# A change to a kernel

A Trainium2 kernel in raw Bass. Each change is traced through the code before it is run; then its result is given, and at the end why.

## The inputs

From the reference program:

~~~python
kernel_name = 'mk_decoder_postln_d1_seqx_r4_a7d312'
~~~

The reference program's inputs, by name, type and shape:

~~~text
x: float32 [16, 128, 256]
ctx_1024: float32 [16, 128, 256]
L0_attn_A: float32 [64, 64]
L0_attn_Bw: float32 [64, 256]
L0_attn_Bb: float32 [64]
L0_attn_Cw: float32 [256, 64]
L0_attn_Cb: float32 [256]
L0_attn_Dw: float32 [256, 256]
L0_attn_Db: float32 [256]
L0_attn_W_ih: float32 [384, 256]
L0_attn_b_ih: float32 [384]
L0_attn_W_hh: float32 [384, 128]
L0_attn_b_hh: float32 [384]
L0_attn_proj_w: float32 [256, 128]
L0_attn_proj_b: float32 [256]
L0_attn_gate_w: float32 [2, 256]
L0_attn_gate_b: float32 [2]
L0_xattn_Wq: float32 [256, 256]
L0_xattn_Wk: float32 [256, 256]
L0_xattn_Wv: float32 [256, 256]
L0_ffn_gate_w: float32 [256, 8]
L0_ffn_gate_b: float32 [8]
L0_ffn_w1: float32 [8, 256, 1024]
L0_ffn_b1: float32 [8, 1024]
L0_ffn_w2: float32 [8, 1024, 256]
L0_ffn_b2: float32 [8, 256]
~~~

## The kernel

This version passes the check below. Parts that the changes do not touch are left out, as marked.

~~~python
from contextlib import ExitStack
import concourse.bass as bass
from concourse import mybir
F32 = mybir.dt.float32
U32 = mybir.dt.uint32
F16 = mybir.dt.float16
BF16 = mybir.dt.bfloat16
ALU = mybir.AluOpType
ACT = mybir.ActivationFunctionType
AX = mybir.AxisListType
B, N, D = 16, 128, 256
SSM, RNN = 64, 128
FF, E = 1024, 8
S = B * N
# ... lines 15 to 21 left out
HD = D // P
# ... lines 23 to 45 left out
def mk_decoder_kernel(nc, xtok, xT, ctxT, consts, AbE, BwT, CwE, DwT, W_ihT, b_rows, bsel, iota, W_hhT, projT,
# ... lines 47 to 49 left out
    with ExitStack() as ctx:
# ... lines 51 to 211 left out
        bank = [ctx.enter_context(nc.psum_tensor(f"bank{i}", [P, 512], F32)) for i in range(8)]
        RZ = bank[0:2]
        NS = bank[2:4]
        FB = bank[4]
        QB = bank[5]
        TB = bank[6]
        SC = bank[7]
        NW = 2 * ST * B
        names = ("w_hh w_k w_v w_rec w_fin w_att w_late w_in w_sel pz_ready c_load ctx_load0 ctx_load1 ctx_load2 ctx_load3 xin0 xin1 xfin0 xfin1 xres0 xres1 "
# ... lines 221 to 224 left out
                 "q_ready qmul_ready qr_ready qh_ready ql_ready sc_ready ret_ready rh_ready rl_ready pv_ready res_ready back_ready "
                 "stat2 var2 eps2 neg2 rstd2 shift2 lg_ready x2_ready rt ract rmm "
# ... lines 227 to 235 left out
        def v_bank(b):
            return TB if b < V_EARLY else (QB, SC)[b % 2]
# ... lines 238 to 245 left out
        def halves(bk):
            return bk[:, 0:2 * (P + E)].rearrange("p (h c) -> p h c", h=2)[:, :, 0:P]
# ... lines 248 to 253 left out
        def _(sp):
# ... lines 255 to 291 left out
            def store_x2(c):
                sp.wait_ge(q["x2_ready"], 2 * c + 3)
# ... lines 294 to 325 left out
        def _(pool):
# ... lines 327 to 345 left out
            def rstd_2(c):
                rstd(q["var2"], q["eps2"], rs2[:], None, q["rstd2"], (ve2[:], mv2[:, :, 1]), c + 1)
# ... lines 348 to 352 left out
            def shift_2(c):
                pool.tensor_tensor(ng2[:], zero[:, 0:2], mv2[:, :, 0], ALU.subtract).then_inc(q["neg2"], 1)
                pool.wait_ge(q["neg2"], c + 1)
                pool.wait_ge(q["rstd2"], c + 1)
# ... lines 357 to 415 left out
                    yield c, min(P, CAP - c * P), slice(e * CT + c, e * CT + c + 1)
            def gather(e):
                if e >= 2:
                    pool.wait_ge(q["xtr_ready"], e - 1)
                for c, m, col in slots(e):
                    pool.indirect_dma_start(
                        xe[e % 2][0:m, c, :], None, x2_d[:, :], bass.IndirectOffsetOnAxis(ap=gix[0:m, col], axis=0),
                        bounds_check=S - 1, oob_is_err=False).then_inc(q[f"xe{e % 2}"], 16)
            def scatter(e):
                pool.wait_ge(q["yt_ready"], 2 * e + 2)
                for c, m, col in slots(e):
                    pool.indirect_dma_start(
                        ybuf[:, :], bass.IndirectOffsetOnAxis(ap=six[0:m, col], axis=0), yt[e % 2][0:m, c, :], None,
                        bounds_check=2 * S - 1, oob_is_err=False).then_inc(q[f"yst{e % 2}"], 16)
            gather(0)
            gather(1)
            pool.wait_ge(q["gix_ready"], 2)
            pool.wait_ge(q["zrow"], 16 * 8)
            for e in range(E):
                if e + 1 < E:
                    norms(e + 1)
                if e + 2 < E:
                    gather(e + 2)
                if e >= 1:
                    scatter(e - 1)
            scatter(E - 1)
            def first_choice(c):
                pool.wait_ge(q["c_w"], c + 1)
                if c >= 2:
                    pool.wait_ge(q["c_b"], 2 * c - 3)
                pool.tensor_tensor(ca[2 * c % 4], yg[c][:, 0, :], x2[:, 2 * c, :], ALU.add).then_inc(q["c_even"], 1)
            def rstd_3(c):
                pool.wait_ge(q["var3"], c + 1)
                pool.tensor_tensor(ng3[:, c, :], zero[:, 0:2], mv3[:, c, :, 0], ALU.subtract).then_inc(q["neg3"], 1)
                pool.tensor_tensor(ve3[:], mv3[:, c, :, 1], epst[:, 0:2], ALU.add).then_inc(q["eps3"], 1)
                pool.wait_ge(q["eps3"], c + 1)
                pool.tensor_tensor(rs3[:, c, :], ve3[:], mhalf[:, 0:2], ALU.pow).then_inc(q["pow3"], 1)
                pool.wait_ge(q["neg3"], c + 1)
                pool.wait_ge(q["pow3"], c + 1)
                pool.tensor_tensor(nm3[:, c, :], ng3[:, c, :], rs3[:, c, :], ALU.mult).then_inc(q["rstd3"], 1)
            first_choice(0)
            for c in range(CHUNKS):
                if c + 1 < CHUNKS:
                    first_choice(c + 1)
                rstd_3(c)
        @block.scalar
        def _(act):
            def rec(g, j, s):
                t = CH * g + ST * j + s
                act.wait_ge(q["rz_ready"], t + 1)
                nc.scalar.activation(od(rzb[:]), RZ[j][:, s * 2 * B:(s + 1) * 2 * B], ACT.Sigmoid).then_inc(q["r_ready"], 1)
                nc.scalar.activation(sgb[:], RZ[j][0:SSM, NW + s * B:NW + (s + 1) * B], ACT.Sigmoid).then_inc(q["sg_ready"], 1)
                act.wait_ge(q["npre_ready"], t + 1)
                nc.scalar.activation(od(nb[:]), od(ub[:]), ACT.Tanh).then_inc(q["n_ready"], 1)
            def gates(n, j):
                act.wait_ge(q["gate_ready"], n + 1)
                for i in range(2):
                    nc.scalar.activation(gxs[:, i:i + 1], RZ[j][:, 3 * P + i:3 * P + i + 1], ACT.Sigmoid, bias=gb[:, i:i + 1]).then_inc(q["gx_ready"], 1)
            def x1T_copy(c, h):
                act.wait_ge(q["x1tr_ready"], c + 1)
                nc.scalar.copy(x1T[:, h, :], TB[:, h * 256:(h + 1) * 256]).then_inc(q["x1T_ready"], 1)
            def x1R_copy(c, first=False):
                act.wait_ge(q["x1T_ready"], 2 * c + 2)
                if not first:
                    act.wait_ge(q["res_ready"], 2 * c)
                nc.scalar.copy(x1R[:], x1T[:]).then_inc(q["x1R_ready"], 1)
            def q_high(c, h):
                act.wait_ge(q["qr_ready"], 2 * c + h + 1)
                nc.scalar.copy(qp[0][:, h, :], qr[:, h, :]).then_inc(q["qh_ready"], 1)
            def norm_1(g):
                act.wait_ge(q["shift1"], g - 1)
                nc.scalar.activation(x1[0][:], s1b[:], ACT.Identity, bias=nm1[:], scale=rs1[:]).then_inc(q["x1_ready"], 1)
# ... lines 488 to 493 stand in the diff
                act.wait_ge(q["ret_ready"], c + 1)
                nc.scalar.copy(rp[0][:], ret[:]).then_inc(q["rh_ready"], 1)
            def w_square(i):
                if i == 0:
                    act.wait_ge(q["w_k"], 16)
                    act.wait_ge(q["w_v"], 16)
                    act.wait_ge(q["w_att"], 16)
                    act.wait_ge(q["csqs"], HD * B)
                else:
                    act.wait_ge(q["wsqs"], i)
                nc.scalar.activation(wsq, (wq, wk, wv)[i][:], ACT.Square, accum_out=sq[:, i:i + 1]).then_inc(q["wsqs"], 1)
            def v_out(b):
                act.wait_ge(q["v_mm"], b + 1)
                nc.scalar.copy(vt[:, b, :], v_bank(b)[:, 0:D]).then_inc(q["v_copy"], 1)
            def c_square(b):
                act.wait_ge(q[f"ctx_load{b // 4}"], 16)
                for h in range(HD):
                    if b > 0:
                        act.wait_ge(q["csqs"], 2 * b - 1 + h)
                    nc.scalar.activation(tm[:, h, 0:N], ctxb[:, h, b * N:(b + 1) * N], ACT.Square,
                                         accum_out=sq[:, 3 + h * B + b:4 + h * B + b]).then_inc(q["csqs"], 1)
            def high(piece):
                i = int(piece[1:])
                if piece[0] == "k":
                    act.wait_ge(q["k_rot"], i + 1)
                    dst, src, k = kp[0][:, i % 2, bass.ts(i // 2, 512)], kT[:, i % 2, bass.ts(i // 2, 512)], 1
                else:
                    act.wait_ge(q["v_copy"], 2 * i + 2)
                    dst, src, k = vp[0][:, 2 * i:2 * i + 2, :], vt[:, 2 * i:2 * i + 2, :], 2
                nc.scalar.activation(dst, src, ACT.Copy, scale=scl[:, k:k + 1]).then_inc(q["kv_hi"], 1)
            def iteration(g):
                for s in range(CH):
                    rec(g, s // ST, s % ST)
                    if s == 1:
                        gates(2 * g - 1, 1)
                    if s == 2:
                        norm_1(g)
                    if s == 5:
                        x1T_copy(g - 1, 0)
# ... lines 533 to 539 stand in the diff
                    if s == 13:
                        x1R_copy(g - 1)
                    if s in (14, 15):
                        norm_2(g - 2, s - 14)
            def early(g, A):
                for s in range(CH):
                    rec(g, s // ST, s % ST)
                    if A and s == 1:
                        gates(2 * g - 1, 1)
                    if A and s == 7:
                        x1T_copy(g - 1, 0)
                        x1T_copy(g - 1, 1)
                    if A and s == 11:
                        x1R_copy(g - 1, True)
                    if s == 13:
                        gates(2 * g, 0)
                    if A and s == 14:
                        q_high(g - 1, 0)
                        q_high(g - 1, 1)
                    if not A:
                        if s in V_FIRST:
                            v_out(V_FIRST.index(s))
                        if 2 <= s < 10:
                            c_square(2 * s - 4)
                            c_square(2 * s - 3)
                        if 10 <= s < 13:
                            w_square(s - 10)
                    else:
                        if s in V_SLOTS:
                            for b in range(2):
                                v_out(V_EARLY + 2 * V_SLOTS.index(s) + b)
                        if s == 1:
                            act.wait_ge(q["scl_done"], 1)
                        for n, piece in enumerate(PIECES):
                            if HI_STEP[n] == s:
                                high(piece)
            act.dma_start(wih[:], W_ihT.rearrange("(h p) r -> p h r", p=P)).then_inc(q["w_in"], 16)
            act.dma_start(bst[:], bsel).then_inc(q["w_sel"], 16)
            act.dma_start(whh[:], W_hhT).then_inc(q["w_hh"], 16)
            act.wait_ge(q["init_v"], INIT_V)
            act.wait_ge(q["init_p"], INIT_P)
            nc.scalar.activation(warm[:], epst[:, 0:1], ACT.Sigmoid)
            early(0, False)
            early(1, True)
            with act.Fori(2, CHUNKS) as g:
                iteration(g)
            gates(TILES - 1, 1)
            ret_high(CHUNKS - 2)
            x1T_copy(CHUNKS - 1, 0)
            x1T_copy(CHUNKS - 1, 1)
            def squares(e, j, i):
                for p in range(4):
                    if p % 2 == 0:
                        act.wait_ge(q[f"w{p // 2 + 1}l{j}"], 16 * i + 16)
                    src = quarter(w1t[j], w2t[j], p)
                    if p > 1 or not (isinstance(e, int) and e == 0):
                        act.wait_ge(q["wsq_ready"], 5 * e + max(p - 1, 0))
                    nc.scalar.activation(wjunk[p % 2].rearrange("p (a b) -> p a b", a=src.shape[1]), src, ACT.Square,
                                         accum_out=wsum2[j][:, p // 2, p % 2:p % 2 + 1]).then_inc(q["wsq_ready"], 1)
                act.wait_ge(q["wsq_ready"], 5 * e + 3)
                nc.scalar.activation(wjunk[0][:, 0:FK], b1t[:, bass.ds(e * FK, FK)], ACT.Square,
                                     accum_out=wsum2[j][:, 0, 2:3]).then_inc(q["wsq_ready"], 1)
            def w_high(e, j, p):
                if p == 0:
                    act.wait_ge(q["wscl_ready"], 4 * e + 1)
                nc.scalar.activation(quarter(w1p[j][0], w2p[j][0], p), quarter(w1t[j], w2t[j], p), ACT.Copy,
                                     scale=wscl[j][:, p // 2:p // 2 + 1]).then_inc(q["w_hi"], 1)
            def exponentials(part, a, b):
                act.wait_ge(q["rt"], RT_EXP[part])
                nc.scalar.activation(pe_[:, a:b, :], pe_[:, a:b, :], ACT.Exp).then_inc(q["ract"], 1)
            exponentials(0, 0, TILES - 4)
            q_high(CHUNKS - 1, 0)
# ... lines 612 to 630 left out
            def expert(i, j):
                e = 2 * i + j
                last = isinstance(e, int) and e == E - 1
# ... lines 634 to 642 left out
                if not (isinstance(e, int) and e >= E - 2):
# ... lines 644 to 672 left out
        def _(pe):
            def mm(out_, lhsT, rhs, start=True, stop=True):
                return nc.tensor.matmul(out_, lhsT, rhs, start=start, stop=stop, skip_group_check=True)
            def in_a(n, j):
                pe.wait_ge(q[f"xin{j}"], 16 * ((n - j) // 2 + 1) if isinstance(n, int) else 8 * n + (16 - 8 * j))
                if not isinstance(n, int) or n >= 2:
# ... lines 679 to 702 left out
                        last = mm((rz + [hn])[i], whp[k][:, i * RNN:(i + 1) * RNN], twice(h), False, False)
                    return last
                if first:
                    pe.wait_ge(q["h2_done"], 1)
                    pe.wait_ge(q["hs_done"], 1)
                    mm(RZ[j][0:SSM, NW:NW + B], at_w[:], hsb[pj][:, ps * B:(ps + 1) * B], False, False)
                    mm(RZ[j][:, 3 * P:3 * P + 16], ones16[:], no[:, 0:16], False, False).then_inc(q["rz_ready"], 1)
                    mm(NS[j][:, NW:NW + 16], ones16[:], no[:, 0:16], False, False).then_inc(q["ns_ready"], 1)
                    return
                pe.wait_ge(q["hs_done"], t + 1)
                mm(RZ[j][0:SSM, NW + s * B:NW + (s + 1) * B], at_w[:], hsb[pj][:, ps * B:(ps + 1) * B], False, False)
                pe.wait_ge(q["h1_done"], t + 1)
                parts(0, od(h1[:]), 2)
                parts(1, od(h1[:]), 2)
                parts(2, od(h1[:]), 2)
                pe.wait_ge(q["h2_done"], t + 1)
                parts(0, h2[:], 1)
                parts(1, h2[:], 1).then_inc(q["rz_ready"], 1)
                parts(2, h2[:], 1).then_inc(q["ns_ready"], 1)
            def fin_a(n, j):
                pe.wait_ge(q[f"xfin{j}"], 16 * ((n - j) // 2 + 1) if isinstance(n, int) else 8 * n + (16 - 8 * j))
                if not isinstance(n, int) or n >= 1:
                    pe.wait_ge(q["fuse_b"], n)
                mm(FB[:, 0:D], hsb[j][:], cwe[:], True, False)
                mm(FB[:, 0:D], xfin_t[j][:, 0, :], dw[:, 0, :], False, False)
            def gate(n, j, h):
                if h == 0:
                    pe.wait_ge(q[f"xfin{j}"], 16 * ((n - j) // 2 + 1) if isinstance(n, int) else 8 * n + (16 - 8 * j))
                last = mm(RZ[j][:, 3 * P:3 * P + 2], xfin_t[j][:, h, :], gw[:, h, :], h == 0, h == 1)
                if h == 1:
                    last.then_inc(q["gate_ready"], 1)
            def gates(n, j):
                for h in range(HD):
                    gate(n, j, h)
            def fin_b(n, j):
                mm(FB[:, 0:D], xfin_t[j][:, 1, :], dw[:, 1, :], False, True)
                mm(FB[:, D:2 * D], ones16[:], bzq[:, RNN:RNN + D], False, False)
                mm(FB[:, D:2 * D], od(hist[j][:]), pw[:], False, True).then_inc(q["fin_ready"], 1)
            def x1_tr(c):
                pe.wait_ge(q["x1_ready"], 2 * c + 2)
                for j in range(2):
                    for h in range(HD):
                        last = mm(TB[:, h * 256 + j * P:h * 256 + (j + 1) * P], x1[j][:, h * P:(h + 1) * P], con("perm"))
                last.then_inc(q["x1tr_ready"], 1)
            def q_proj(c, o):
                if o == 0:
                    pe.wait_ge(q["x1T_ready"], 2 * c + 2)
                for h in range(HD):
                    last = mm((TB, FB)[o][:, 0:256], wq[:, h, o * P:(o + 1) * P], x1T[:, h, :], h == 0, h == 1)
                last.then_inc(q["q_ready"], 1)
            def scores(c, part, drain=False):
                bk = NS[0] if drain else SC
                if part == 0 and not drain:
                    pe.wait_ge(q["x2_ready"], 2 * c + 1)
                    pe.wait_ge(q["lg_ready"], 2 * c + 1)
                if part == 0:
                    pe.wait_ge(q["ql_ready"], 2 * c + 2)
                for b in range(part * B // 2, (part + 1) * B // 2):
                    for i, (x, y, h) in enumerate((x, y, h) for x, y in PAIRS for h in range(HD)):
                        last = mm(bk[:].rearrange("p (c x) -> p c x", c=2)[:, :, b * CH:(b + 1) * CH], kp[x][:, h, b * N:(b + 1) * N],
                                  twice(of_batch(qp[y][:, h, :], b)), i == 0, i == 5)
                if part == 1:
                    last.then_inc(q["sc_ready"], 1)
            def mix(c, part, drain=False):
                bk = (NS[1], RZ[1]) if drain else (QB, SC)
                if part == 0:
                    pe.wait_ge(q["rl_ready"], c + 1)
                for b in range(part * B // 2, (part + 1) * B // 2):
                    for h in range(HD):
                        for i, (x, y) in enumerate(PAIRS):
                            last = mm(bk[h][:].rearrange("p (c j b t) -> p c j b t", c=2, j=2, b=B)[:, :, :, b, :],
                                      vp[x][:, b, h * P:(h + 1) * P], twice(rp[y][:, b, :]), i == 0, i == 2)
# ... lines 775 to 783 stand in the diff
                i, o = u // 2, u % 2
                pe.wait_ge(q[f"ctx_load{i}"], 16)
                if i >= 1:
                    pe.wait_ge(q["k_mul"], 4 * i - 2 + 2 * o)
                for h in range(HD):
                    last = mm((QB, SC)[o][:], wk[:, h, o * P:(o + 1) * P], ctxb[:, h, bass.ts(i, 512)], h == 0, h == 1)
                last.then_inc(q["k_mm"], 1)
            def v_mm(b):
                if b == V_EARLY:
                    pe.wait_ge(q["k_mul"], 14)
                elif b == V_EARLY + 1:
                    pe.wait_ge(q["k_mul"], 16)
                elif b > 0:
                    pe.wait_ge(q["v_copy"], b if b < V_EARLY else b - 1)
                for h in range(HD):
                    last = mm(v_bank(b)[:, 0:D], ctxb[:, h, b * N:(b + 1) * N], wv[:, h, :], h == 0, h == 1)
                last.then_inc(q["v_mm"], 1)
            def sums():
                pe.wait_ge(q["wsqs"], 3)
                pe.wait_ge(q["csqs"], HD * B)
                pe.wait_ge(q["w_late"], 80)
                pe.wait_ge(q["v_copy"], V_EARLY)
                mm(TB[:, 64:67], ones[:], sq[:, 0:3])
                for h in range(HD):
                    mm(TB[:, 96:96 + B], ones[:], sq[:, 3 + h * B:3 + (h + 1) * B], h == 0, h == 1)
                for h in range(HD):
                    last = mm(TB[:, 72:72 + E], ones[:], rgw[:, h, :], h == 0, h == 1)
                last.then_inc(q["nsum"], 1)
            def iteration(g, has_next):
                for s in range(CH):
                    rec(g, s // ST, s % ST)
                    if s == 0:
                        fin_a(2 * g - 1, 1)
                        gates(2 * g - 1, 1)
                    if s == 1:
                        fin_b(2 * g - 1, 1)
                    if s in (2, 3):
                        scores(g - 2, s - 2)
                    if s == 4:
                        in_a(2 * g + 1, 1)
                    if s == 5:
                        x1_tr(g - 1)
                    if s == 6:
# ... lines 827 to 834 stand in the diff
                        pe.wait_ge(q["qmul_ready"], 2 * g)
                        fin_a(2 * g, 0)
                    if s == 12:
                        back(g - 2)
                    if s == 13:
                        fin_b(2 * g, 0)
                    if has_next and s == 14:
                        in_a(2 * g + 2, 0)
                    if has_next and s == 15:
                        in_b(0)
            def early(g, A):
                for s in range(CH):
                    rec(g, s // ST, s % ST, not A and s == 0)
                    if not A and s == 0:
                        pe.wait_ge(q["wsplit"], 2)
                    if A and s == 0:
                        fin_a(2 * g - 1, 1)
                        gates(2 * g - 1, 1)
                    if A and s == 1:
                        pe.wait_ge(q["gcent"], 1)
                        pe.wait_ge(q["nrm_done"], 1)
                        fin_b(2 * g - 1, 1)
                    if s == 3:
                        in_a(2 * g + 1, 1)
                    if s == 5:
                        in_b(1)
                    if A and s == 6:
                        x1_tr(g - 1)
                    if A and s in (8, 9):
                        q_proj(g - 1, s - 8)
                    if s == 12:
                        if not A:
                            pe.wait_ge(q["w_fin"], 16 * 5)
                            pe.wait_ge(q["pw_ready"], 1)
                        else:
                            pe.wait_ge(q["qmul_ready"], 2 * g)
                        fin_a(2 * g, 0)
                        gates(2 * g, 0)
                    if s == 13:
                        fin_b(2 * g, 0)
                    if s == 14:
                        in_a(2 * g + 2, 0)
                    if s == 15:
                        in_b(0)
                    if not A:
                        if s == 0:
                            pe.wait_ge(q["w_k"], 16)
                        if s == 1:
                            pe.wait_ge(q["w_v"], 16)
                        if s % 2 == 0:
                            k_mm(s // 2)
                        if s in V_FIRST:
                            v_mm(V_FIRST.index(s))
                        if s == 15:
                            sums()
                    else:
                        if s in V_SLOTS:
                            for b in range(2):
                                v_mm(V_EARLY + 2 * V_SLOTS.index(s) + b)
                        if s == 15:
                            pe.wait_ge(q["kv_lo"], 16)
            no = zero[:].bitcast(F16)[0:3 * 32, :]
            pe.wait_ge(q["pz_ready"], 2)
            for i in range(PE_WARM):
                mm(SC[:], ones16[:], no)
            for bk in RZ + NS:
                mm(bk[:], ones16[:], no)
            pe.wait_ge(q["xin0"], 16)
            pe.wait_ge(q["w_in"], 32)
            in_half(0, 0)
            in_b(0)
            pe.wait_ge(q["bsplit"], 4)
# ... lines 907 to 919 left out
            gates(TILES - 1, 1)
# ... lines 921 to 934 left out
            pe.wait_ge(q["x2_ready"], 2 * c + 1)
# ... lines 936 to 938 left out
            for i, name in enumerate(("le", "diag", "lt")):
                last = mm(bank[0][:, 0:E * TILES], con(name), flat[i], i == 0, i == 2)
            last.then_inc(q["rmm"], 1)
            def norms(e, j, bk=1):
                pe.wait_ge(q["wsq_ready"], 5 * e + 5)
                mm(bank[bk][:, 384:390], ones[:], wsum2[j][:].rearrange("p w k -> p (w k)")).then_inc(q["wnsum"], 1)
# ... lines 945 to 955 left out
            def rows_T(e, j, i, free=True):
# ... lines 957 to 959 left out
                if not (isinstance(e, int) and e == 0):
# ... lines 961 to 966 left out
            def hidden(e, j, f):
# ... lines 968 to 971 left out
                for h in range(HD):
                    for n, (a, b) in enumerate(PAIRS):
# ... lines 974 to 984 left out
            def expert(i, j, first=False, last_=False):
                e = 2 * i + j
                pe.wait_ge(q["xlo_ready"], 2 * e + 2)
                for f in range(FK):
                    hidden(e, j, f)
                    if f == 1 and not last_:
                        if not (first or isinstance(e, int) and e < 2):
                            pe.wait_ge(q["yt_ready"], 2 * e - 2)
                        norms(e + 1, 1 - j)
                    if f == 4 and not last_:
                        rows_T(e + 1, 1 - j, i + j, not (first or isinstance(e, int) and e < 2))
                if not first:
                    pe.wait_ge(q["yT_ready"], 2 * e)
                for f in range(FK):
# ... lines 999 to 1001 left out
                    for h in range(HD):
                        for n, (a, b) in enumerate(PAIRS):
# ... lines 1004 to 1024 left out
        def _(dve):
# ... lines 1026 to 1030 left out
                nc.vector.tensor_tensor_scan(ub[:], rzb[:, 0:2 * B], NS[j][:, s * 32:s * 32 + 32], 0.0,
                                             ALU.mult, ALU.add).then_inc(q["npre_ready"], 1)
                nc.vector.tensor_scalar(ev(mb[:]), od(rzb[:, 2 * B:4 * B]), hneg[:, 0:1], hup[:, 0:1], ALU.mult, ALU.add)
                nc.vector.tensor_tensor(od(mb[:]), od(rzb[:, 2 * B:4 * B]), h_of(pj, ps), ALU.mult).then_inc(q["zh_ready"], 1)
                dve.wait_ge(q["sg_ready"], t + 1)
                nc.vector.tensor_tensor(hsb[j][0:SSM, s * B:(s + 1) * B], RZ[j][0:SSM, NW + s * B:NW + (s + 1) * B], sgb[:],
                                        ALU.mult).then_inc(q["hs_done"], 1)
                dve.wait_ge(q["zh_ready"], t + 1)
                dve.wait_ge(q["n_ready"], t + 1)
                nc.vector.tensor_tensor_scan(h1[:], nb[:], mb[:], 0.0, ALU.mult, ALU.add).then_inc(q["h1_done"], 1)
                nc.vector.tensor_tensor_scan(hist[j][:, s * 32:(s + 1) * 32], nb[:], mb[:], 0.0, ALU.mult, ALU.add).then_inc(q["hist_done"], 1)
                dve.wait_ge(q["hist_done"], t + 1)
                nc.vector.tensor_tensor(h2[:], h_of(j, s), od(h1[:]), ALU.subtract).then_inc(q["h2_done"], 1)
            def fuse(n, j, part):
                if part == 0:
                    dve.wait_ge(q["gx_ready"], 2 * n + 2)
                    dve.wait_ge(q["fin_ready"], n + 1)
                    dve.wait_ge(q[f"xres{j}"], 16 * ((n - j) // 2 + 1) if isinstance(n, int) else 8 * n + (16 - 8 * j))
                    nc.vector.scalar_tensor_tensor(s1a[:], FB[:, 0:D], gxs[:, 0:1], xres[j][:], ALU.mult, ALU.add).then_inc(q["fuse_a"], 1)
                else:
                    dve.wait_ge(q["fuse_a"], n + 1)
                    if not isinstance(n, int):
                        dve.wait_ge(q["x1_ready"], n)
                    nc.vector.scalar_tensor_tensor(s1b[:], FB[:, D:2 * D], gxs[:, 1:2], s1a[:], ALU.mult, ALU.add).then_inc(q["fuse_b"], 1)
            def stats_1(n):
                dve.wait_ge(q["fuse_b"], n + 1)
                nc.vector.bn_stats(st1[:], s1b[:]).then_inc(q["stat1"], 1)
                dve.wait_ge(q["init_v"], INIT_V)
                dve.wait_ge(q["stat1"], n + 1)
                nc.vector.bn_aggr(mv1[:], st1[:]).then_inc(q["var1"], 1)
            def norm_1(n, j):
                dve.wait_ge(q["rstd1"], n + 1)
                nc.vector.tensor_scalar(x1[j][:], s1b[:], mv1[:, 0:1], rs1[:], ALU.subtract, ALU.mult).then_inc(q["x1_ready"], 1)
            def turn(c, o, i):
                dve.wait_ge(q["q_ready"], 2 * c + o + 1)
                n, w = ((0, 0), (2, 1), (3, 0), (1, 1))[2 * o + i]
                tab = cq[:, bass.ds(c * CH + w * N, CH)].rearrange("p (j t) -> p j t", j=2).unsqueeze(2).to_broadcast([P, 2, B, ST])
                last = nc.vector.tensor_tensor(tm[:, n, :].rearrange("p (j b t) -> p j b t", j=2, b=B),
                                               (TB, FB)[o][:, 0:256].rearrange("p (j b t) -> p j b t", j=2, b=B), tab, ALU.mult)
                if i == 1:
                    last.then_inc(q["qmul_ready"], 1)
            def rotate(c, o):
                for i in range(2):
                    turn(c, o, i)
            def q_low(c):
                for h in range(HD):
                    dve.wait_ge(q["qh_ready"], 2 * c + h + 1)
                    nc.vector.tensor_tensor(qp[1][:, h, :], qr[:, h, :], qp[0][:, h, :], ALU.subtract).then_inc(q["ql_ready"], 1)
            def ret_low(c):
                dve.wait_ge(q["rh_ready"], c + 1)
                nc.vector.tensor_tensor(rp[1][:], ret[:], rp[0][:], ALU.subtract).then_inc(q["rl_ready"], 1)
            def decay(c, bk=SC):
                dve.wait_ge(q["sc_ready"], c + 1)
                m = con("mask")[:, bass.ts(c, CH)].unsqueeze(1).to_broadcast([P, B, CH])
                nc.vector.tensor_tensor(ret[:], bk[:, 0:B * CH].rearrange("p (b t) -> p b t", t=CH), m,
                                        ALU.mult).then_inc(q["ret_ready"], 1)
            def residual(c, h, bk=(QB, SC)):
                if h == 0:
                    dve.wait_ge(q["x1R_ready"], c + 1)
                    dve.wait_ge(q["pv_ready"], c + 1)
                nc.vector.scalar_tensor_tensor(sT[:, h, :], bk[h][:, 0:256], und[:, 2:3], x1R[:, h, :],
                                               ALU.mult, ALU.add).then_inc(q["res_ready"], 1)
            def stats_2(c):
                dve.wait_ge(q["back_ready"], c + 1)
                for i, bk in enumerate((QB, SC)):
                    for h in range(HD):
                        last = nc.vector.bn_stats(st2[:, i, h, :], halves(bk)[:, h, :])
                last.then_inc(q["stat2"], 1)
            def var_2(c):
                dve.wait_ge(q["init_v"], INIT_V)
                dve.wait_ge(q["stat2"], c + 1)
                for i in range(2):
# ... lines 1103 to 1112 stand in the diff
            def norm_2(c, j):
                bk = (QB, SC)[j]
                nc.vector.tensor_scalar(x2[:, bass.ds(2 * c + j, 1), :].rearrange("p o (h d) -> p (o h) d", h=HD), halves(bk), mv2[:, j, 0:1],
                                        rs2[:, j:j + 1], ALU.subtract, ALU.mult).then_inc(q["x2_ready"], 1)
            def k_rotate(m):
                i, o = m // 4, m % 4 // 2
                if m == 0:
                    dve.wait_ge(q["c_load"], 16)
                if m % 2 == 0:
                    dve.wait_ge(q["k_mm"], m // 2 + 1)
                if m % 4 == 0 and i >= 2:
                    dve.wait_ge(q["k_rot"], 2 * i - 2)
                n, name = ((0, "cosk"), (3, "sink"), (2, "cosk"), (1, "sink"))[m % 4]
                nc.vector.tensor_tensor(k_products(i)[:, n, :].rearrange("p (b t) -> p b t", t=N),
                                        (QB, SC)[o][:].rearrange("p (b t) -> p b t", t=N),
                                        con(name).unsqueeze(1).to_broadcast([P, 4, N]), ALU.mult).then_inc(q["k_mul"], 1)
            def norms():
                dve.wait_ge(q["nsum"], 1)
                for h in range(HD):
                    nc.vector.scalar_tensor_tensor(rgi[:, h, (1 - h) * P:(1 - h) * P + E], TB[:, 72:72 + E], -1.0 / D, rgw[:, h, :], ALU.mult, ALU.add)
                    last = nc.vector.tensor_copy(rgi[:, h, h * E:h * E + P], ident)
                last.then_inc(q["gcent"], 1)
                nc.vector.tensor_reduce(nrm[:, 3:4], TB[:, 96:96 + B], AX.X, ALU.max).then_inc(q["cguard"], 1)
                nc.vector.tensor_copy(nrm[:, 0:3], TB[:, 64:67]).then_inc(q["cguard"], 1)
                dve.wait_ge(q["cguard"], 2)
                nc.vector.tensor_scalar(nrm[:], nrm[:], TINY, None, ALU.max).then_inc(q["nrm_done"], 1)
            def scales():
                dve.wait_ge(q["inv_done"], 1)
                nc.vector.tensor_scalar(scl[:, 0:1], inv[:, 0:1], Q_UP, None, ALU.mult)
                nc.vector.tensor_scalar(scl[:, 1:3], inv[:, 1:3], inv[:, 3:4], K_UP, ALU.mult, ALU.mult).then_inc(q["scl_done"], 1)
            def tables():
                dve.wait_ge(q["scl_done"], 1)
                nc.vector.tensor_scalar(cq[:], cst[:, CC["cosq"][0]:CC["sinq"][1]], scl[:, 0:1], None, ALU.mult).then_inc(q["scl_done"], 1)
                nc.vector.tensor_scalar(und[:, 0:1], scl[:, 0:1], scl[:, 1:2], scl[:, 2:3], ALU.mult, ALU.mult).then_inc(q["scl_done"], 1)
                dve.wait_ge(q["scl_done"], 3)
                nc.vector.reciprocal(und[:, 1:2], und[:, 0:1]).then_inc(q["scl_done"], 1)
                dve.wait_ge(q["scl_done"], 4)
                nc.vector.tensor_scalar(und[:, 2:3], und[:, 1:2], 1.0 / RET_DOWN, None, ALU.mult).then_inc(q["scl_done"], 1)
            def low(n):
                i = int(PIECES[n][1:])
                dve.wait_ge(q["kv_hi"], n + 1)
                if PIECES[n][0] == "k":
                    w = bass.ts(i // 2, 512)
                    dst, src, first, k = kp[1][:, i % 2, w], kT[:, i % 2, w], kp[0][:, i % 2, w], 1
                else:
                    w = slice(2 * i, 2 * i + 2)
                    dst, src, first, k = vp[1][:, w, :], vt[:, w, :], vp[0][:, w, :], 2
                nc.vector.scalar_tensor_tensor(dst, src, scl[:, k:k + 1], first, ALU.mult, ALU.subtract).then_inc(q["kv_lo"], 1)
            def iteration(g):
                for s in range(CH):
                    rec(g, s // ST, s % ST)
                    if s == 0:
                        stats_1(2 * g - 2)
                    if s in (1, 2):
                        fuse(2 * g - 1, 1, s - 1)
                    if s == 3:
                        stats_1(2 * g - 1)
                    if s == 4:
                        norm_1(2 * g - 1, 1)
                    if s == 5:
                        decay(g - 2)
                    if s == 6:
                        ret_low(g - 2)
                    if s == 7:
                        turn(g - 1, 0, 0)
                    if s == 8:
                        turn(g - 1, 0, 1)
                        turn(g - 1, 1, 0)
                    if s == 9:
                        turn(g - 1, 1, 1)
                    if s in (10, 11):
                        residual(g - 2, s - 10)
                    if s == 12:
                        stats_2(g - 2)
                    if s == 13:
# ... lines 1188 to 1196 stand in the diff
                    if A:
                        if s == 0:
                            stats_1(2 * g - 2)
                        if s == 1:
                            norm_1(2 * g - 2, 0)
                        if s in (2, 3):
                            fuse(2 * g - 1, 1, s - 2)
                        if s == 4:
                            stats_1(2 * g - 1)
                        if s == 5:
                            norm_1(2 * g - 1, 1)
                        if s in (9, 10):
                            rotate(g - 1, s - 9)
                    if s in (14, 15):
                        fuse(2 * g, 0, s - 14)
                    if not A:
                        if s >= 1:
                            k_rotate(s - 1)
                        if s == 10:
                            dve.wait_ge(q["w_fin"], 16 * 5)
                            nc.vector.tensor_scalar(pw[:], pw[:], hdown[:, 0:1], None, ALU.mult).then_inc(q["pw_ready"], 1)
                        if s == 15:
                            norms()
                    else:
                        if s == 0:
                            k_rotate(15)
                        if s == 1:
                            scales()
                        if s == 8:
                            tables()
                        for n in range(len(PIECES)):
                            if LO_STEP[n] == s:
                                low(n)
            nc.vector.memset(ones16[:], 1.0).then_inc(q["pz_ready"], 1)
            nc.vector.memset(zero[:], 0.0).then_inc(q["pz_ready"], 1)
            nc.vector.memset(rzb[:], 0.0).then_inc(q["init_v"], 1)
            nc.vector.memset(nb[:], 0.0).then_inc(q["init_v"], 1)
            nc.vector.memset(hist[1][:], 0.0).then_inc(q["init_v"], 1)
            nc.vector.memset(hsb[1][0:SSM, :], 0.0).then_inc(q["init_v"], 1)
            for j in range(2):
                nc.vector.memset(hsb[j][SSM:SSM + 2, :], 1.0).then_inc(q["init_v"], 1)
            for j in range(2):
                nc.vector.memset(wsum2[j][:], 0.0).then_inc(q["init_v"], 1)
            nc.vector.memset(h1[:], 0.0).then_inc(q["h1_done"], 1)
            nc.vector.memset(h2[:], 0.0).then_inc(q["h2_done"], 1)
            nc.vector.memset(mb[:], 0.0).then_inc(q["hs_done"], 1)
            nc.vector.memset(st2[:], 0.0).then_inc(q["x2_ready"], 1)
            nc.vector.memset(lg[:], 0.0).then_inc(q["lg_ready"], 1)
            dve.wait_ge(q["w_rec"], 16)
            nc.vector.tensor_copy(bzp[:], bz[:]).then_inc(q["bsplit"], 1)
            dve.wait_ge(q["bsplit"], 1)
            nc.vector.tensor_tensor(bzr, bz[:], bzp[:], ALU.subtract).then_inc(q["bsplit"], 1)
            nc.vector.tensor_copy(bzq[0:32, :], bzp[0:32, :])
            dve.wait_ge(q["bsplit"], 2)
            nc.vector.tensor_copy(bzq[64:96, :], bzr[64:96, :]).then_inc(q["bsplit"], 1)
            nc.vector.tensor_copy(bzq[32:64, :], bzr[32:64, :])
            dve.wait_ge(q["bsplit"], 3)
            nc.vector.tensor_tensor(bzq[64:96, :], bzr[64:96, :], bzq[64:96, :], ALU.subtract).then_inc(q["bsplit"], 1)
            dve.wait_ge(q["w_hh"], 16)
            nc.vector.tensor_reduce(hmax[:], whh[:], AX.X, ALU.max, apply_absolute_value=True).then_inc(q["hscale"], 1)
            dve.wait_ge(q["hscale"], 1)
            nc.vector.tensor_scalar(hup[:], hmax[:], 1.0 / W_TOP, 1.0, ALU.mult, ALU.max).then_inc(q["hscale"], 1)
            dve.wait_ge(q["hscale"], 2)
            nc.vector.reciprocal(hdown[:], hup[:]).then_inc(q["hscale"], 1)
            nc.vector.tensor_scalar(hneg[:], hup[:], -1.0, None, ALU.mult).then_inc(q["hscale"], 1)
            dve.wait_ge(q["hscale"], 4)
            nc.vector.tensor_scalar(whp[0][:], whh[:], hdown[:, 0:1], None, ALU.mult).then_inc(q["wsplit"], 1)
            dve.wait_ge(q["wsplit"], 1)
            nc.vector.scalar_tensor_tensor(whp[1][:], whh[:], hdown[:, 0:1], whp[0][:], ALU.mult, ALU.subtract).then_inc(q["wsplit"], 1)
            dve.wait_ge(q["init_p"], INIT_P)
            early(0, False)
            early(1, True)
# ... lines 1269 to 1284 left out
            def soften(a, b, part):
                def bk(ap):
                    return ap.unsqueeze(2).to_broadcast([P, b - a, E])
                t = slice(a, b)
                dve.wait_ge(q["lg_ready"], b + 1)
                then(nc.vector.tensor_reduce(mx[:, t], lg[:, t, :], AX.X, ALU.max))
                then(nc.vector.tensor_tensor(pe_[:, t, :], lg[:, t, :], bk(mx[:, t]), ALU.subtract))
# ... lines 1292 to 1295 left out
                then(nc.vector.tensor_tensor(pe_[:, t, :], pe_[:, t, :], bk(mx[:, t]), ALU.mult))
# ... lines 1297 to 1314 left out
            for j in range(2):
                logits(c - 1, j)
# ... lines 1317 to 1321 left out
            logits(c, 0)
            logits(c, 1)
# ... lines 1324 to 1362 left out
            def norms(e, j, bk=1):
                dve.wait_ge(q["wnsum"], e + 1)
                nc.vector.tensor_reduce(wtot[j][:], bank[bk][:, 384:390].rearrange("p (w k) -> p w k", w=2), AX.X, ALU.add).then_inc(q["wnrm_ready"], 1)
# ... lines 1366 to 1410 left out
            def expert(i, j, last=False):
# ... lines 1412 to 1423 left out
                for p in range(4):
                    if not last:
                        w_low(e + 1, 1 - j, p)
                    if p == 3 and not (isinstance(e, int) and e == 0):
                        pi = i if j else i - 1
                        results(e - 1, 1 - j, None if isinstance(e, int) and e < 3 else 16 * CT * pi)
# ... lines 1430 to 1552 left out
~~~

## The check

Each version is built for the chip and then run in the instruction-level simulator with its race detector on. The run must end, and the outputs must be finite and agree with the reference within bounds. A version can fail by a data race, a semaphore race, a deadlock, NaN or inf, wrong values, a read of memory that it has not written, or a refusal by the build. The simulator fills memory that was never written with NaN and refuses most reads of bytes that still belong to an earlier tile. The race detector takes semaphore waits and drains, with what follows from them, as order. Queue order serves between TensorE's matmuls and transposes, except in the row-tile case below; on another engine it does not order a compute instruction's write after an earlier compute instruction's read, whatever the distance. It also counts as data races, when nothing orders them, two engines on one PSUM bank and 32-partition quadrant, reads included; two matmuls from different row tiles of one tiling mode into one bank and quadrant; and two Pool instructions in which different Q7 cores both read or both write the same 16 partitions, the cores being counted from each operand's start partition. A wait on an engine's compute instruction covers its earlier compute instructions. Most reads of SBUF or PSUM bytes last written under another tensor's name are refused, padding included.

## Change 1, to the kernel above

~~~diff
--- before.py
+++ after.py
@@ -488,6 +488,8 @@
             def norm_2(c, j):
                 if j == 0:
                     act.wait_ge(q["shift2"], c + 1)
+                else:
+                    act.wait_ge(q["lg_ready"], 2 * c + 2)
                 nc.scalar.activation(x2[:, bass.ds(2 * c + j, 1), :].rearrange("p o (h d) -> p (o h) d", h=HD), halves((QB, SC)[j]), ACT.Identity,
                                      bias=nm2[:, j:j + 1], scale=rs2[:, j:j + 1]).then_inc(q["x2_ready"], 1)
             def ret_high(c):
@@ -533,7 +535,7 @@
                     if s == 6:
                         ret_high(g - 2)
                         x1T_copy(g - 1, 1)
-                    if s == 10:
+                    if s == 12:
                         gates(2 * g, 0)
                     if s in (11, 12):
                         q_high(g - 1, s - 11)
@@ -775,9 +777,10 @@
                 if part == 1:
                     last.then_inc(q["pv_ready"], 1)
             def back(c):
-                pe.wait_ge(q["res_ready"], 2 * c + 2)
                 for j, bk in enumerate((QB, SC)):
                     for h in range(HD):
+                        if j == 0:
+                            pe.wait_ge(q["res_ready"], 2 * c + 1 + h)
                         last = mm(bk[:, h * P:h * P + P + E], sT[:, h, j * P:(j + 1) * P], rgi[:, h, :], h == 0, h == 1)
                 last.then_inc(q["back_ready"], 1)
             def k_mm(u):
@@ -827,8 +830,8 @@
                         in_b(1)
                     if s in (7, 8):
                         q_proj(g - 1, s - 7)
-                        if s == 8:
-                            gates(2 * g, 0)
+                    if s in (8, 11):
+                        gate(2 * g, 0, s // 11)
                     if s in (9, 10):
                         mix(g - 2, s - 9)
                     if s == 11:
@@ -1103,10 +1106,9 @@
                     last = nc.vector.bn_aggr(mv2[:, i, :], st2[:, i, :, :])
                 last.then_inc(q["var2"], 1)
             def logits(c, j):
-                if j == 0:
-                    dve.wait_ge(q["rstd2"], c + 1)
-                if not isinstance(c, int):
-                    dve.wait_ge(q["x2_ready"], 2 * c + j + 2)
+                dve.wait_ge(q["rstd2"], c + 1)
+                if not isinstance(c, int) and j == 0:
+                    dve.wait_ge(q["x2_ready"], 2 * c + 2)
                 bk = (QB, SC)[j]
                 nc.vector.scalar_tensor_tensor(lg[:, bass.ds(2 * c + j, 1), :].rearrange("p o e -> p (o e)"), bk[:, P:P + E], rs2[:, j:j + 1],
                                                rgbt[:], ALU.mult, ALU.add).then_inc(q["lg_ready"], 1)
@@ -1188,9 +1190,8 @@
                         var_2(g - 2)
                     if s in (13, 14):
                         fuse(2 * g, 0, s - 13)
-                    if s == 15:
-                        logits(g - 2, 0)
-                        logits(g - 2, 1)
+                    if s in (14, 15):
+                        logits(g - 2, 15 - s)
             def early(g, A):
                 for s in range(CH):
                     rec(g, s // ST, s % ST)
~~~

### Trace

**Step 1. Hunks in diff order.**
- H1, scalar `norm_2`: j=1 gains a wait `lg_ready >= 2c+2`. It reads QB (j=0) or SC (j=1), nm2 and rs2, and writes x2.
- H2, scalar `iteration`: `gates(2g, 0)` moves from s=10 to s=12. It reads RZ[0] and writes gxs.
- H3, PE `back`: the single wait `res_ready 2c+2` becomes 2c+1 before h=0 and 2c+2 before h=1, both at j=0. Banks QB and SC, buffer sT.
- H4, PE `iteration`: `gates(2g, 0)` at s=8 splits into `gate(2g,0,0)` at s=8 and `gate(2g,0,1)` at s=11, on RZ[0] columns 384–385.
- H5, vector `logits`: the rstd2 wait applies to both j. The x2_ready wait remains for j=0 only, at 2c+2.
- H6, vector `iteration`: `logits(g-2, 1)` at s=14 and `logits(g-2, 0)` at s=15.

**Step 2. Counts for H1, H5 and H6.** `memset(st2)` and `memset(lg)` start x2_ready and lg_ready at 1, and each chunk adds two to each. In the loop c = g-2.
- First trip, c=0: `logits(0,1)` takes lg_ready 1→2, and `norm_2(0,1)` waits for 2. `norm_2(0,0)` takes x2_ready 1→2, and `logits(0,0)` waits for 2.
- c=3: `logits(3,1)` takes lg_ready 7→8, wait 8. `norm_2(3,0)` takes x2_ready 7→8, wait 8.
- Last trip, g = CHUNKS-1, c = CHUNKS-3: the same formulas.

Each wait is met by exactly the intended increment. In the loop lg_ready rises only from the vector engine and x2_ready only from the scalar engine, so no other increment can stand in.

**Step 3. Can these waits form a cycle?** Vector s=14: `rec`, `fuse(2g,0,1)`, then `logits(c,1)`, which needs rstd2 c+1. That comes from Pool after `var_2` at vector s=13, so nothing later is needed. Scalar s=14: `rec`, then `norm_2(c,0)`, needing shift2 from Pool. Vector s=15: `rec`, then `logits(c,0)`, needing scalar s=14. Scalar s=15: `rec`, then `norm_2(c,1)`, needing vector s=14. Vector `rec` at s=15 needs scalar `rec` at s=15, which stands ahead of `norm_2(c,1)`. Every dependence points backward, so no cycle exists.

**Step 4. Do scalar and vector meet on QB or SC?** PSUM collisions count reads against reads, as the Trainium skill's PSUM page states. SC: `logits(c,1)` reads it, and then `norm_2(c,1)` after lg_ready 2c+2. QB: `norm_2(c,0)` reads it, and then `logits(c,0)` after x2_ready 2c+2. The unordered pairs are `norm_2(c,0)` with `logits(c,1)`, and `norm_2(c,1)` with `logits(c,0)`; each pair is on different banks. `stats_2` reads both banks earlier, and shift2 follows stat2 through var2. PE finished `back` before `back_ready`.

The next PE writer of these banks is `scores(c+1, 0)`, which waits x2_ready 2(c+1)+1 = 2c+3 and lg_ready 2c+3, so all four reads are over. No collision on either bank.

**Step 5. What did the dropped `x2_ready 2c+3` wait protect?** The vector engine no longer learns directly that `norm_2(c,1)` ended.
- rs2 and nm2 are rewritten by Pool for c+1 after var2 c+2. That follows stat2, `back_ready` and PE `back(c+1)`, which stands behind the `scores(c+1)` wait for 2c+3. The scalar reads are therefore over.
- rs2 as read by the vector engine: var2 c+2 is a later vector increment than both logits, and covers them.
- mv2 is read by Pool's ng2 instruction in `shift_2`. The vector engine rewrites mv2 after `logits(c,0)`, which waits for `norm_2(c,0)`, which waits for shift2. This path is kept.
- rs2 read by the first `logits(c,1)`: the rstd2 wait is now unconditional, so the swapped order is covered.

**Step 6. The drain.** The vector engine has its own `norm_2`, incrementing x2_ready too. Could it pass the scalar's last `norm_2(CHUNKS-3, 1)`? The scalar queue issues `ret_high(CHUNKS-2)` after the loop, and `ret_low` waits on rh_ready, which covers that earlier scalar instruction. Chunk CHUNKS-2 cannot reach residual and normalization without its mix, which waits rl_ready. So the two engines' increments are ordered. The printed drain calls use j=0 then j=1 with integer c, so only a redundant rstd2 wait is added. `soften` waits lg_ready b+1; for b = TILES-4, an even number, both tiles of each chunk are in the count, so the swapped order does not matter. Part of the drain is left out.

**Step 7. H3, early QB write.** `back(c)` j=0, h=0 starts a group in QB after `res_ready 2c+1`. Readers of QB before it: `residual(c,0)` reads `bk[0]` = QB and is done; `residual(c,1)` reads SC. The matmul reads sT[:,0,·], written by `residual(c,0)`. For h=1 the wait is 2c+2, so sT[:,1,·] is written. Only then come the j=1 writes to SC, after `residual(c,1)` finished reading it. For c=0 the values are 1 and 2, for c=3 they are 7 and 8. In the drain the last `residual` uses banks not printed at its call, and the lines around `pe.wait_ge(q["x2_ready"], 2 * c + 1)` are left out; what is printed shows no reader of QB left between the two residuals.

**Step 8. H4, split group in RZ[0].** `gate(2g,0,0)` has start=True at s=8, so it clears the bits of the whole RZ[0] bank; `gate(2g,0,1)` at s=11 has start=False and must still find its columns' bits set. PE between them: `rec` s=9..11 with j = s//8 = 1 uses RZ[1] and NS[1]; `q_proj(g-1,1)` is issued ahead of the first half and writes FB; `mix` writes QB and SC. No other RZ[0] write lies between them, so the bits of columns 384–385 stay set and the second half adds.

Does the clear hurt an open group? RZ[0]'s recurrent groups ended at s=7, and `in_a(2g+2, 0)` begins only at s=14. Readers of RZ[0] at s=7 are over: PE `rec` at s=8 waits hs_done, h1_done and h2_done for step 7, which follow the scalar sigmoids. The xfin wait at h==0 covers both halves of xfin_t, and `fin_b` at s=13 reads the same tile later still.

**Step 9. H2, the later read of RZ[0].** `gates(2g,0)` waits gate_ready 2g+1, raised by PE at s=11, before the PE's wait `qmul_ready 2g` (vector s=8, 9). No cycle. Is the scalar read of RZ[0] done before PE `in_a(2g+2,0)` writes it at s=14? PE `rec` at s=14 waits h2_done for step 13; the vector engine there waited n_ready of step 13; on the scalar queue that tanh follows the s=12 gates. So the read is covered, with one step to spare.

gxs: `fuse(2g-1)` read it at vector s=1, 2, long before s=12. `fuse(2g,0,0)` at s=13 waits gx_ready 4g+2. `q_high(g-1,1)`, now behind the gates at s=12, needs only Pool's qr_ready.

**Step 10. Weighing.** Every changed operand keeps its shape and engine, and no new buffer appears. No fault was found in the printed lines. The riskiest new access is `logits(c,1)` reading SC before the scalar engine does, closed by `act.wait_ge(q["lg_ready"], 2 * c + 2)`; next is the split gate group, closed by `rec` at s=8..11 using RZ[1]. The remaining doubt is the hidden drain. The forecast is a pass.

Verdict before the run: it passes the check (chance of passing: 90 in 100).

### Result

The version passed the check. It also gave the right result on a Trainium2 chip.

## Why change 1 passed

A near version failed with a data race:

~~~text
PsumBankConflict: PSUM bank conflict (core 0): Activation READ(bank0) and the earlier PE WRITE(bank0) both use PSUM bank 0, partitions 0-31, and nothing orders them: the earlier instruction is PE instruction #646 and engine Activation is only synchronized with PE instructions through #640.
Prior Instruction I-2422 :  PE Matmult wait:S[xfin0]>=R[PE_tmp_2419] out=[dt.float32@bank0_set+384:[[512, 128], [1, 2]]] in=[dt.float32@gw_set:[[4, 128], [1, 2]], dt.float32@xfin_t0_set:[[256, 128], [1, 128]]] start_tensor_calc=True stop_tensor_calc=False tile_size=(128, 128) tile_position=(0, 0) 
[cut]
~~~

From that version to this one:

~~~diff
--- before.py
+++ after.py
@@ -536,5 +536,5 @@
                         ret_high(g - 2)
                         x1T_copy(g - 1, 1)
-                    if s == 10:
+                    if s == 12:
                         gates(2 * g, 0)
                     if s in (11, 12):
@@ -778,7 +778,8 @@
                     last.then_inc(q["pv_ready"], 1)
             def back(c):
-                for h in range(HD):
-                    pe.wait_ge(q["res_ready"], 2 * c + 1 + h)
-                    for j, bk in enumerate((QB, SC)):
+                for j, bk in enumerate((QB, SC)):
+                    for h in range(HD):
+                        if j == 0:
+                            pe.wait_ge(q["res_ready"], 2 * c + 1 + h)
                         last = mm(bk[:, h * P:h * P + P + E], sT[:, h, j * P:(j + 1) * P], rgi[:, h, :], h == 0, h == 1)
                 last.then_inc(q["back_ready"], 1)
@@ -828,8 +829,8 @@
                     if s == 6:
                         in_b(1)
-                    if s in (6, 7):
-                        gate(2 * g, 0, s - 6)
                     if s in (7, 8):
                         q_proj(g - 1, s - 7)
+                    if s in (8, 11):
+                        gate(2 * g, 0, s // 11)
                     if s in (9, 10):
                         mix(g - 2, s - 9)
~~~

The change splits the gate group in RZ[0] (bank0). Its first half, `gate(2 * g, 0, s // 11)` at s=8, writes columns 384 and 385 with start=True, and it must come after the Activation engine's last recurrent read of that bank at s=7. PE `rec` at s=8 waits `pe.wait_ge(q["h1_done"], t + 1)`. Counting the memset's increment, this means step 7's h1 is done; h1 waited n_ready, and that tanh follows step 7's sigmoids on the scalar queue. From s=8 to s=15 the recurrence uses RZ[1]. The scalar gate read waits gate_ready, raised only by the second half at s=11.

The near version put the halves at s=6 and 7. There rz_ready lets the sigmoid of the same step read bank0 while PE goes on to the gate. The message shows that write: bank0+384, start True, stop False, PE #646, with Activation synchronized only through #640. The reader is not printed; likely it is a step-6 sigmoid in `rec`.

The rule comes from the message and the Trainium skill's PSUM page: two engines may not touch one bank and 32-partition quadrant unordered, and different columns do not help. This version also gave the right result on a chip; the near version's chip behaviour is not run.

The trace in hindsight. Step 8 decided it: "PE `rec` at s=8 waits hs_done, h1_done and h2_done for step 7" is the order that the near version lacked. Step 10 ranked this place second, behind the SC read.

Step 9 does not show "with one step to spare". On its own premise that `in_a` writes RZ[0] at s=14, PE `rec` at s=14 covers scalar work only up to step 13's tanh. Gates after `rec` at s=13 would not be covered by PE `rec` at s=14, so on this path the spare is zero.

What `in_a` writes, Pool's slots for rstd2 and shift2 in step 3, and the drain in steps 6 and 7 rested partly on left-out lines. The pass settles the drain doubt for the simulator, and the chip's result was right as well.

To carry over. When a matmul is moved to another slot in a bank and 32-partition quadrant that another engine also reads, check that a wait issued before the matmul on PE follows that engine's last read before it, and that the engine's later reads wait for an increment that covers the matmul, even if the columns differ.
